# A change to a kernel

A Trainium2 kernel in raw Bass. Each change is traced through the code before it is run; then its result is given, and at the end why.

## The inputs

From the reference program:

~~~python
kernel_name = 'mk_conv_attn_hybrid_d2_conv_nchw384_bd3b13'
~~~

The reference program's inputs, by name, type and shape:

~~~text
x: float32 [8, 384, 32, 32]
L0_conv_norm_w: float32 [384]
L0_conv_in_proj_w: float32 [768, 384]
L0_conv_conv1d_w: float32 [384, 4]
L0_conv_conv1d_b: float32 [384]
L0_conv_x_proj_w: float32 [56, 384]
L0_conv_dt_proj_w: float32 [384, 24]
L0_conv_dt_proj_b: float32 [384]
L0_conv_A_log: float32 [384, 16]
L0_conv_D_param: float32 [384]
L0_conv_out_proj_w: float32 [384, 384]
L0_conv_scale_mod: float32 [1]
L0_conv_dw_w: float32 [384, 3, 3]
L0_conv_dw_b: float32 [384]
L0_conv_res_scale: float32 [1]
L1_attn_Wq: float32 [384, 384]
L1_attn_bq: float32 [384]
L1_attn_Wk: float32 [384, 384]
L1_attn_bk: float32 [384]
L1_attn_Wv: float32 [384, 384]
L1_attn_bv: float32 [384]
L1_attn_Wo: float32 [384, 384]
L1_attn_bo: float32 [384]
L1_ffn_c_fc_1: float32 [1536, 32]
L1_ffn_c_fc_2: float32 [1, 12]
L1_ffn_c_proj_1: float32 [32, 1536]
L1_ffn_c_proj_2: float32 [12, 1]
~~~

## The kernel

This version passes the check below. Parts that the changes do not touch are left out, as marked.

~~~python
from contextlib import ExitStack
import concourse.bass as bass
from concourse import mybir
F32 = mybir.dt.float32
BF16 = mybir.dt.bfloat16
ALU = mybir.AluOpType
ACT = mybir.ActivationFunctionType
AX = mybir.AxisListType.X
NB, C, HH, WW = 8, 384, 32, 32
L = HH * WW
KT = C // 128
HALF = L // 2
NS = 16
NTAP = 4
RANK = 24
NH, DH = 6, 64
QT = L // 128
FF = 1536
NF = FF // 128
KI = 32
WP = WW + 2
UP = L + 2 * (NTAP - 1)
ROWS = 2 * NS * KT
DROWS = NS * KT
VK = KT - 1
NG2 = 2 * NS
NHB = 5
YIN = 16 * 2 * NS
LAG = 2
(V_NW, V_CB, V_DTB, V_D, V_DWB, V_BQ, V_BK, V_BV, V_BO) = range(9)
V_CW, V_DW, V_A = 9, 13, 22
NV = V_A + NS
GROUPS = []
# ... lines 34 to 40 left out
NG = len(GROUPS)
# ... lines 42 to 59 left out
    out, at = [[] for _ in range(ROWS)], 0.0
    for kind, n, w in ITEMS:
# ... lines 62 to 64 left out
SLOTS = slots()
NEXT = ("next_square", "next_mean", "next_norm")
CROWDED = [n for n in range(1, NG + 1) if any({("values", n - 1), ("scores", n)} <= set(row) for row in SLOTS)]
# ... lines 68 to 71 left out
def hybrid_block(nc, x, chan, scal, k128, k32, w_in, w_x, w_dt, w_out, wq, wk, wv, wo, fc1, fc2, pr1, pr2, kept, bc_rows, out):
    with ExitStack() as ctx:
        def sb(name, shape, dt=F32):
            return ctx.enter_context(nc.sbuf_tensor(name, shape, dt))
        def sem(name):
            return ctx.enter_context(nc.semaphore(name))
        vec = sb("vec", [128, KT, NV])
# ... lines 79 to 83 left out
        rs_col, g_col, eps6, eps5, bq_s = tiny[:, 0:1], tiny[:, 1:2], tiny[:, 2:3], tiny[:, 3:4], tiny[:, 4:7]
        xp_w = sb("xp_w", [128, KT, 56])
        w_qp, w_ko, v_w = (sb(n, [128, KT, C]) for n in ("w_qp", "w_ko", "v_w"))
        q_w, op_w = w_qp, w_qp
# ... lines 88 to 95 left out
        stat = sb("stat", [128, 3, 4])
# ... lines 97 to 102 left out
        hb = [sb(f"hb{i}", [128, L]) for i in range(NHB)]
# ... lines 104 to 106 left out
        dtr = [narrow[32:32 + RANK, :], narrow[96:96 + RANK, :]]
        rr = narrow[64:64 + KI, :]
        fc_raw, fc_part = (t[:, 0:2, :].rearrange("p k t -> p (k t)")[:, 0:FF] for t in (zs, y))
        early = du_f[:, 0, 0:256]
        xa = sb("xa", [128, KT, L])
# ... lines 112 to 115 left out
        prob = sb("prob", [128, L])
# ... lines 117 to 125 left out
        gate = du_f
        soft = [[hb[0], hb[1], hb[2]], [tiled(area1)[:, k, :] for k in range(KT)]]
        uc = [uc_f, uc_b]
# ... lines 129 to 131 left out
        lnx_of = [xn1, xn2]
# ... lines 133 to 135 left out
        ctxk = xn_area[:, :].rearrange("p (j c) -> p j c", j=QT)
        hid = area0[:, 0:2 * FGRP * HALF].rearrange("p (s f t) -> p s f t", s=2, f=FGRP)
        pBC = [ctx.enter_context(nc.psum_tensor(f"pBC{i}", [128, L], F32)) for i in range(2)]
        pW = ctx.enter_context(nc.psum_tensor("pW", [128, 4, HALF], F32))
        bc_raw = [pt[64 * d:64 * d + 32, :] for d in range(2)]
# ... lines 141 to 147 left out
        pad_zero, sq_ready, ms_ready, ms_log, rstd_ready, xn_ready, ip_ready, ip_evac = (
            sem(n) for n in ("pad_zero", "sq_ready", "ms_ready", "ms_log", "rstd_ready", "xn_ready", "ip_ready",
                             "ip_evac"))
        dw_step, dwt_ready, dwp_step, sig_ready, loc_ready, xres_ready, cv_step, uc_ready = (
            sem(n) for n in ("dw_step", "dwt_ready", "dwp_step", "sig_ready", "loc_ready", "xres_ready",
                             "cv_step", "uc_ready"))
        xd_ready, xd_evac, yd_ready = (sem(n) for n in ("xd_ready", "xd_evac", "yd_ready"))
        dt_ready, relu_done, sp_abs, sp_exp, sp_ready, delta_ready, du_ready = (
            sem(n) for n in ("dt_ready", "relu_done", "sp_abs", "sp_exp", "sp_ready", "delta_ready", "du_ready"))
        da_ready, m1_done, scan_done, m2_done = (
            sem(n) for n in ("da_ready", "m1_done", "scan_done", "m2_done"))
        y_in = [sem(f"y_in{k}") for k in range(KT)]
        bc_out = [sem(f"bc_out{d}") for d in range(2)]
        b_in = [sem(f"b_in{i}") for i in range(2)]
        c_in = [sem(f"c_in{i}") for i in range(2)]
# ... lines 163 to 170 stand in the diff
        ct_ready, ct_evac, wo_ready, wo_add = (sem(n) for n in ("ct_ready", "ct_evac", "wo_ready", "wo_add"))
        xr_ready, xr_step, fc_ready, h_ready, r_done, r_evac, fo_ready, x2_ready = (
            sem(n) for n in ("xr_ready", "xr_step", "fc_ready", "h_ready", "r_done", "r_evac", "fo_ready",
                             "x2_ready"))
        LOG_EXP = "natural_log_exp_and_others"
        def at(per, b, n):
            v = b * per + n
            return max(v, 0) if isinstance(v, int) else v
        def alone(b):
            return isinstance(b, int) and b == NB
        def scores_bank(b, n):
# ... lines 182 to 187 stand in the diff
            iteration(0, True, False, True)
            with eng.Fori(1, NB - 1) as b:
                iteration(b, True, True, True)
            iteration(NB - 1, True, True, False)
            iteration(NB, False, True, False)
        def rows():
            return [(r, r // DROWS, r % DROWS // KT, r % KT) for r in range(ROWS)]
# ... lines 195 to 298 left out
        def _(pe):
            pe.wait_ge(consts_in, NCONST)
            rep = prob[0:12, C:2 * C]
            for k in range(KT):
                pe.matmul(pW[:, 0, k:k + 1], rep[:, 128 * k:128 * k + 128], small[0:12, 2:3], start=True, stop=True)
            pe.matmul(pW[0:KI, 1, 0:C], small[0:12, 3:4].broadcast_to([12, KI]), rep, start=True, stop=True)
            pe.wait_ge(prep_pool, 1)
            pe.matmul(pW[:, 2, 0:2], small[0:1, 32:33].broadcast_to([1, 128]), small[0:1, 0:2],
                      start=True, stop=True).then_inc(prep_pe, 1)
            pe.wait_ge(prep_dve, 1)
            def project(bank, w, cols, src, toks, done):
                for k in range(KT):
                    mm = pe.matmul(bank, w[:, k, cols], src[:, k, toks], start=(k == 0), stop=(k == KT - 1))
                mm.then_inc(done, 1)
            def in_project(b, part):
                if part == 0:
# ... lines 315 to 328 stand in the diff
                                       start=(k == 0), stop=(k == KT - 1))
                    mm.then_inc(ip_ready, 1)
            def average(bank, src, toks, done):
                for k in range(KT):
                    mm = pe.matmul(bank, ones_c, src[:, k, toks], start=(k == 0), stop=(k == KT - 1))
                mm.then_inc(done, 1)
# ... lines 335 to 342 stand in the diff
                for c in range(2):
                    mm = pe.matmul(dt_bank[g][:, c * HALF:(c + 1) * HALF], dt_w[d][:, 128 * k:128 * k + 128],
                                   dtr[d][:, c * HALF:(c + 1) * HALF], start=True, stop=True)
                mm.then_inc(dt_ready, 1)
            def scores(b, n):
                a, bank = b - 1, scores_bank(b, n)
                pe.wait_ge(pj_evac, at(NPJ, a, NPJ))
                if alone(b):
                    pe.wait_ge(m2_done, at(ROWS, a, ROWS))
                    if n >= 2:
                        pe.wait_ge(p_ready, at(NG, a, n - 1))
                elif n:
                    pe.wait_ge(p_ready, at(NG, a, n))
                for h, i, c0 in GROUPS[n]:
# ... lines 357 to 364 left out
                    mm = pe.matmul(bank[:, end - 128:end], ident_bf[:, :], causal_bf[:, :], start=False, stop=True)
                mm.then_inc(s_ready, 1)
            def transpose_prob(b, g):
                a = b - 1
                pe.wait_ge(p_ready, at(NG, a, g + 1))
                for half in range(2):
# ... lines 371 to 374 left out
                    for j in range(4):
                        mm = pe.transpose(prob_bank(b, half)[:, 128 * j:128 * j + 128],
                                          prob[:, half * HALF + 128 * j:half * HALF + 128 * j + 128], ident)
                    mm.then_inc(tr_ready, 1)
            def item(kind, n, b):
# ... lines 380 to 382 left out
                elif kind == "ln_mean":
                    for c in range(2):
                        if n == 0:
                            pe.wait_ge(xa_ready, at(6, a, 6))
                            pe.wait_ge(relu_done, at(6, latest(b), 6))
                            pe.wait_ge(sp_abs, at(6, latest(b), 6))
                        else:
                            pe.wait_ge(wo_add, at(6, a, 6))
                        average(pW[:, 2 * c, :], xa, slice(c * HALF, (c + 1) * HALF), ln_mean)
                elif kind == "ln_var":
                    for c in range(2):
                        pe.wait_ge(ln_sq, at(4, a, 2 * n + c + 1))
                        average(pW[:, 2 * c + 1, :], sq_of[n],
                                slice(c * HALF, (c + 1) * HALF), ln_var)
                elif kind == "proj":
                    if n == 0:
                        pe.wait_ge(q_in, at(16, a, 16))
                    elif n == 6:
# ... lines 401 to 408 stand in the diff
                    if n < 12:
                        m, c = n % 6 // 2, n % 2
                        project(bank, (q_w, k_w)[n // 6], slice(128 * m, 128 * m + 128), xn1,
                                slice(c * HALF, (c + 1) * HALF), pj_ready)
                    else:
                        j = n - 12
                        for k in range(KT):
                            mm = pe.matmul(bank[:, 0:C], xn1[:, k, 128 * j:128 * j + 128], v_w[:, k, :],
                                           start=(k == 0), stop=(k == KT - 1))
                        mm.then_inc(pj_ready, 1)
                elif kind == "scores" and alone(b):
# ... lines 420 to 429 left out
                elif kind == "values":
                    if n:
# ... lines 432 to 435 left out
                        for t, (h, i, c0) in enumerate(GROUPS[g]):
                            for j in range(i + 1):
                                mm = pe.matmul(pW[:, 3, DH * t:DH * t + DH], pt[:, c0 + 128 * j:c0 + 128 * j + 128],
                                               vtok[:, j, DH * h:DH * h + DH], start=(j == 0), stop=(j == i))
                        mm.then_inc(pv_done, 1)
                elif kind == "ctx_t":
                    m, c = n // 2, n % 2
                    pe.wait_ge(ctx_ready, at(NG, a, NG))
                    if n >= 4:
                        pe.wait_ge(ct_evac, at(6, a, n - 3))
                    for j in range(4):
                        mm = pe.transpose(pW[:, n % 4, 128 * j:128 * j + 128],
                                          ctxk[:, 4 * c + j, 128 * m:128 * m + 128], ident)
                    mm.then_inc(ct_ready, 1)
                elif kind == "wo":
# ... lines 451 to 453 left out
                    pe.wait_ge(ct_evac, at(6, a, 6))
                    if n >= 4:
                        pe.wait_ge(wo_add, at(6, a, n - 3))
# ... lines 457 to 464 stand in the diff
                                           xn2[:, k, c * HALF:(c + 1) * HALF], start=(k == 0), stop=(k == KT - 1))
                        mm.then_inc(xr_ready, 1)
                elif kind == "mlp":
                    c, q = n // (NFG + 1), n % (NFG + 1)
                    g = c * NFG + q
                    toks = slice(c * HALF, (c + 1) * HALF)
                    def hidden():
# ... lines 472 to 476 left out
                        for f in range(FGRP):
# ... lines 478 to 480 left out
                            mm = pe.matmul(pW[:, f, :], fc_bf[0:2 * KI, 128 * ft:128 * ft + 128],
# ... lines 482 to 485 left out
                    if q >= 1:
# ... lines 487 to 489 left out
                        for f in range(FGRP):
                            ft = FGRP * (q - 1) + f
                            mm = pe.matmul(pW[0:KI, 3, :], pr_w[:, ft, :], hid[:, (g - 1) % 2, f, :],
                                           start=(ft == 0), stop=(ft == NF - 1))
                        mm.then_inc(r_done, 1)
                elif kind == "mlp_out":
                    pe.wait_ge(r_evac, at(2, a, n + 1))
                    for m in range(KT):
                        mm = pe.matmul(pW[:, m, :], kout_w[:, 128 * m:128 * m + 128],
                                       rr[:, n * HALF:(n + 1) * HALF], start=True, stop=True)
                    mm.then_inc(fo_ready, 1)
                elif kind == "next_mean":
                    pe.wait_ge(x2_ready, at(2, b, 0))
                    pe.wait_ge(xd_evac, at(4, b + 1, 0))
                    pe.wait_ge(sq_ready, at(3, b + 1, 3))
                    for c in range(2):
                        average(pW[:, c, :], xsq, slice(c * HALF, (c + 1) * HALF), ms_ready)
            def iteration(b, layer0, layer1, more):
                if layer0:
# ... lines 509 to 526 stand in the diff
                    if more:
                        if not layer1:
                            item("next_mean", 0, b)
                        in_project(b + 1, 0)
                    for t in range(6):
                        m, c = t // 2, t % 2
                        if t == 0:
                            pe.wait_ge(yz_ready, at(3, b, 3))
                            pe.wait_ge(op_in, at(16, b, 16))
# ... lines 536 to 544 stand in the diff
                        item(kind, i, b)
            samples(pe, iteration)
        @block.scalar
        def _(act):
            act.wait_ge(consts_in, NCONST)
            act.wait_ge(prep_pool, 3)
            act.activation(vec[:, :, V_A:V_A + NS], vec[:, :, V_A:V_A + NS], ACT.Exp).then_inc(prep_act, 1)
            act.copy(ident_bf[:, :], ident)
            act.copy(causal_bf[:, :], early[:, 0:128]).then_inc(prep_act, 1)
# ... lines 554 to 564 stand in the diff
                act.wait_ge(dt_ready, at(6, b, 3 * d + k + 1))
                act.activation(soft[d][k][:, :], dt_bank[KT * d + k][:, :], ACT.Abs,
                               bias=vec[:, k, V_DTB:V_DTB + 1]).then_inc(sp_abs, 1)
            def soft_exp(b, d, k):
                act.wait_ge(sp_abs, at(6, b, 3 * d + k + 1))
                act.activation(soft[d][k][:, :], soft[d][k][:, :], ACT.Exp, scale=-1.0).then_inc(sp_exp, 1)
            def soft_log(b, d, k):
                act.wait_ge(sp_exp, at(6, b, 3 * d + k + 1))
                act.activation(soft[d][k][:, :], soft[d][k][:, :], ACT.Ln, bias=1.0).then_inc(sp_ready, 1)
            def decay(b, r):
                d, k = r // DROWS, r % KT
                n = r % DROWS // KT
                act.wait_ge(m2_done, at(ROWS, b, r - 1))
                if r % DROWS < KT:
                    act.wait_ge(delta_ready, at(6, b, 3 * d + k + 1))
                act.activation(pBC[r % 2][:, :], delta[d][:, k, :], ACT.Exp,
                               scale=vec[:, k, V_A + n:V_A + n + 1]).then_inc(da_ready, 1)
            def tap(b, j):
                if j == 0:
                    act.wait_ge(xn_ready, at(3, b, 3))
                    act.wait_ge(m1_done, at(ROWS, b, 0))
                    for k in range(KT):
                        act.wait_ge(y_in[k], at(YIN, b, 0))
# ... lines 588 to 597 stand in the diff
                    act.wait_ge(ip_ready, at(12, b, t + 1))
                    act.wait_ge(pad_zero, at(6, b, 6))
                    act.copy(up[:, m, NTAP - 1 + c * HALF:NTAP - 1 + (c + 1) * HALF], pW[:, t % 4, :])\
# ... lines 601 to 606 stand in the diff
                act.wait_ge(pj_evac, at(NPJ, a, NPJ))
                if h >= 2:
                    act.wait_ge(s_ready, at(NG, a, LAST[h - 2] + 1))
                act.copy(q_pad[h % 2][p0:p0 + DH, :], qT[p0:p0 + DH, h // 2, :]).then_inc(qp_ready, 1)
            def item(kind, n, b, early):
                a = b - 1
                if kind == "step_bc" and early:
                    narrow_copies(b, 1)
                elif kind == "step_in" and not early:
                    soft_abs(b, 1, n)
                    soft_exp(b, 1, n)
                    act.wait_ge(kept_out, at(16, b, 16))
                    act.activation(delta[1][:, n, :], dt_bank[KT + n][:, :], ACT.Relu,
                                   bias=vec[:, n, V_DTB:V_DTB + 1]).then_inc(relu_done, 1)
                elif kind == "step_log" and not early:
                    for k in range(KT):
                        soft_log(b, 1, k)
                elif kind == "ln_var" and early:
                    for c in range(2):
                        if n == 0:
                            act.wait_ge(du_ready, at(6, latest(b), 3))
                        act.wait_ge(ln_xc, at(4, a, 2 * n + c + 1))
                        toks = slice(c * HALF, (c + 1) * HALF)
                        act.activation(sq_of[n][:, :, toks], lnx_of[n][:, :, toks], ACT.Square).then_inc(ln_sq, 1)
                elif kind == "ln_scale" and early:
                    if n == 0:
                        act.wait_ge(bc_out[0], at(16, latest(b), 16))
# ... lines 634 to 645 stand in the diff
                    bank = pW[:, n % 4, :]
                    if n < 12:
                        m, c = n % 6 // 2, n % 2
                        toks = slice(c * HALF, (c + 1) * HALF)
                        if n >= 6:
                            act.wait_ge(delta_ready, at(6, latest(b), 6))
                        if n < 6:
                            ev = act.activation(qT[:, m, toks], bank, ACT.Identity, bias=bq_s[:, m:m + 1], scale=0.125)
                        else:
                            ev = act.activation(kT[:, m, toks], bank, ACT.Identity, bias=vec[:, m, V_BK:V_BK + 1])
                    else:
                        ev = act.copy(vtok[:, n - 12, :], bank[:, 0:C])
                    ev.then_inc(pj_evac, 1)
                elif kind == "scores" and early:
                    for h in range(NH):
                        if n == (max(0, FIRST[h] - 2) if h < 2 else LAST[h - 2] + 1):
                            pad_query(b, h)
                elif kind == "values" and early:
                    if n:
                        g = n - 1
                        for half in range(2):
                            act.wait_ge(tr_ready, at(2 * NG, a, 2 * g + half + 1))
                            if g:
                                act.wait_ge(pv_done, at(NG, a, g))
                            act.copy(pt[:, half * HALF:(half + 1) * HALF], prob_bank(b, half)).then_inc(pt_ready, 1)
                    if n < NG:
# ... lines 672 to 680 stand in the diff
                            st = 2 * (n % 2) + t
                            end = c0 + 128 * (i + 1)
# ... lines 683 to 688 stand in the diff
                    act.activation(ctxT[:, m, c * HALF:(c + 1) * HALF], pW[:, n % 4, :], ACT.Identity,
                                   bias=vec[:, m, V_BV:V_BV + 1]).then_inc(ct_evac, 1)
                elif kind == "mlp_in" and not early:
                    act.wait_ge(xr_ready, at(2, a, 2))
                    act.wait_ge(pv_done, at(NG, a, NG))
                    act.copy(xr_a, pS).then_inc(xr_step, 1)
                elif kind == "mlp" and not early:
                    c, q = n // (NFG + 1), n % (NFG + 1)
                    g = c * NFG + q
                    if q < NFG:
# ... lines 699 to 701 left out
                        act.activation(hid[:, g % 2, :, :], pW[:, 0:FGRP, :], ACT.Gelu).then_inc(h_ready, 1)
# ... lines 703 to 707 left out
                elif kind == "next_square" and early:
                    act.wait_ge(xn_in, at(16, b + 1, 16))
                    act.wait_ge(xr_ready, at(2, b, 0))
                    act.wait_ge(cv_step, at(24, b + 1, 0))
                    for k in range(KT):
                        act.activation(xsq[:, k, :], xnext[:, k, :], ACT.Square).then_inc(sq_ready, 1)
                elif kind == "next_mean" and not early:
                    act.wait_ge(ms_ready, at(2, b + 1, 2))
                    act.wait_ge(tr_ready, at(2 * NG, b, 0))
                    act.activation(rstd[:, :], pS, ACT.Ln, bias=eps6).then_inc(ms_log, 1)
                    act.wait_ge(ms_log, at(1, b + 1, 1))
                    act.activation(rstd[:, :], rstd[:, :], ACT.Exp, scale=-0.5).then_inc(rstd_ready, 1)
            def iteration(b, layer0, layer1, more):
                if layer0:
                    if isinstance(b, int) and b == 0:
                        act.preload_act_table_set(LOG_EXP)
# ... lines 724 to 755 stand in the diff
                            item(kind, i, b, True)
                        if r + 1 < ROWS:
                            decay(b, r + 1)
# ... lines 759 to 771 left out
        def _(dve):
# ... lines 773 to 799 left out
            def relu(b, k):
                dve.wait_ge(sp_abs, at(6, b, k + 1))
                dve.wait_ge(da_ready, at(ROWS, b, 0))
                dve.tensor_scalar(delta[0][:, k, :], dt_bank[k][:, :], vec[:, k, V_DTB:V_DTB + 1], 0.0,
                                  ALU.add, ALU.max).then_inc(relu_done, 1)
            def soft_sum(b, d, k):
                dve.wait_ge(relu_done, at(6, b, 3 * d + k + 1))
                dve.wait_ge(sp_ready, at(6, b, 3 * d + k + 1))
                dve.tensor_tensor(delta[d][:, k, :], delta[d][:, k, :], soft[d][k][:, :], ALU.add)\
                   .then_inc(delta_ready, 1)
            def times_u(b, d, k):
                dve.wait_ge(delta_ready, at(6, b, 3 * d + k + 1))
                if d == 0:
                    dve.wait_ge(m1_done, at(ROWS, b, 0))
                    dve.wait_ge(xres_ready, at(3, b, 3))
                else:
                    dve.wait_ge(yd_ready, at(6, b, 6))
                dve.tensor_tensor(du[d][:, k, :], delta[d][:, k, :], uc[d][:, k, :], ALU.mult).then_inc(du_ready, 1)
            def depthwise(b, lo, hi):
                for step in range(lo, hi):
                    j, k = step // VK, step % VK
                    win = xnp[:, k, j // 3:j // 3 + HH, j % 3:j % 3 + WW]
                    acc = gate[:, k, :].rearrange("p (h w) -> p h w", w=WW)
                    w = vec[:, k, V_DW + j:V_DW + j + 1]
                    if j == 0:
                        dve.wait_ge(xn_ready, at(3, b, k + 1))
                        dve.tensor_scalar(acc, win, w, vec[:, k, V_DWB:V_DWB + 1], ALU.mult, ALU.add)\
                           .then_inc(dw_step, 1)
                    else:
                        dve.wait_ge(dw_step, at(9 * VK, b, step - VK + 1))
                        dve.scalar_tensor_tensor(out=acc, in0=win, scalar=w, in1=acc, op0=ALU.mult,
                                                 op1=ALU.add).then_inc(dw_step, 1)
            def finish(b, t):
                m, c = t // 2, t % 2
                toks = slice(c * HALF, (c + 1) * HALF)
# ... lines 835 to 841 stand in the diff
                    d, j, k = step // 12, step % 12 // KT, step % KT
                    off = j if d == 0 else 2 * (NTAP - 1) - j
                    src, w = up[:, k, off:off + L], vec[:, k, V_CW + j:V_CW + j + 1]
                    if j == 0:
                        dve.wait_ge(ip_evac, at(12, b, 2 * k + 2))
                        dve.wait_ge(xn_ready, at(3, b, 3))
                        dve.wait_ge(m1_done, at(ROWS, b, 0))
                        dve.tensor_scalar(uc[d][:, k, :], src, w, None, ALU.mult).then_inc(cv_step, 1)
                    else:
                        dve.wait_ge(cv_step, at(24, b, step - 2))
                        dve.scalar_tensor_tensor(out=uc[d][:, k, :], in0=src, scalar=w, in1=uc[d][:, k, :],
                                                 op0=ALU.mult, op1=ALU.add).then_inc(cv_step, 1)
            def skip(b, d):
                for k in range(KT):
                    dve.wait_ge(uc_ready, at(6, b, 3 * d + k + 1))
                    dcol = vec[:, k, V_D:V_D + 1]
                    if d == 0:
                        dve.wait_ge(op_ready, at(6, b, 0))
                        dve.tensor_scalar(y[:, k, :], uc[0][:, k, :], dcol, None, ALU.mult).then_inc(yd_ready, 1)
                    else:
                        dve.wait_ge(yd_ready, at(6, b, k + 1))
                        dve.scalar_tensor_tensor(out=y[:, k, :], in0=uc[1][:, k, :], scalar=dcol,
                                                 in1=y[:, k, :], op0=ALU.mult, op1=ALU.add).then_inc(yd_ready, 1)
# ... lines 865 to 870 left out
            def output_row(b, r, n, k, d):
# ... lines 872 to 875 left out
                dve.tensor_tensor(hb[r % NHB][:, :], pBC[r % 2][:, :], c_row[g % 2][:, :], ALU.mult)\
                   .then_inc(m2_done, 1)
            def item(kind, n, b, early):
                a = b - 1
                if kind == "step_sum" and not early:
                    soft_sum(b, 1, n)
                    times_u(b, 1, n)
                elif kind == "ln_mean" and not early:
                    for c in range(2):
                        toks = slice(c * HALF, (c + 1) * HALF)
                        if n == 0:
                            dve.wait_ge(ip_ready, at(12, latest(b), 12))
                        dve.wait_ge(ln_mean, at(4, a, 2 * n + c + 1))
                        dve.tensor_tensor(lnx_of[n][:, :, toks], xa[:, :, toks],
# ... lines 890 to 900 stand in the diff
                        dve.wait_ge(p_ready, at(NG, a, n - 1))
                    for t, (h, i, c0) in enumerate(GROUPS[n]):
                        st = 2 * (n % 2) + t
                        mx = dve.tensor_reduce(stat[:, 0, st:st + 1], scores_bank(b, n)[:, c0:c0 + 128 * (i + 1)], AX, ALU.max,
                                               negate=True)
                    mx.then_inc(nmax_ready, 1)
                elif (kind == "scores" and early == (n not in CROWDED) and n >= 2
                      or kind == "values" and not early and n == NG):
# ... lines 909 to 921 stand in the diff
                    dve.wait_ge(wo_ready, at(6, a, n + 1))
                    dve.scalar_tensor_tensor(out=xa[:, m, toks], in0=pW[:, n % 4, :], scalar=vec[:, m, V_BO:V_BO + 1],
                                             in1=xa[:, m, toks], op0=ALU.add, op1=ALU.add).then_inc(wo_add, 1)
                elif kind == "mlp_in" and not early:
# ... lines 926 to 933 left out
                elif kind == "mlp_out" and not early:
                    toks = slice(n * HALF, (n + 1) * HALF)
# ... lines 936 to 938 left out
                elif kind == "next_norm" and early:
# ... lines 940 to 946 left out
                    for k in range(KT):
                        dve.scalar_tensor_tensor(out=xnp[:, k, 1:1 + HH, 1:1 + WW],
                                                 in0=xnext[:, k, :].rearrange("p (h w) -> p h w", w=WW),
                                                 scalar=vec[:, k, V_NW:V_NW + 1],
                                                 in1=rstd[:, :].rearrange("p (h w) -> p h w", w=WW),
                                                 op0=ALU.mult, op1=ALU.mult).then_inc(xn_ready, 1)
            def iteration(b, layer0, layer1, more):
# ... lines 954 to 982 stand in the diff
                        scan_row(b, r, n, k, d)
                        output_row(b, r, n, k, d)
                        for kind, i in beside(r, layer1, more):
# ... lines 986 to 997 left out
        def _(pool):
            pool.memset(small[0:1, 32:33], 1.0).then_inc(prep_pool, 1)
            pool.memset(narrow[:, :], 0.0).then_inc(prep_pool, 1)
            pool.memset(stat[:, :, :], 0.0).then_inc(prep_pool, 1)
            def item(kind, n, b):
                a = b - 1
                if (kind, n) == ("proj", 14):
                    pool.wait_ge(pj_ready, at(NPJ, a, 12))
                    pool.memset(q_pad[0], 0.0).then_inc(pad_e, 1)
# ... lines 1007 to 1018 stand in the diff
                    pool.wait_ge(b_in[g % 2], at(16 * NS, b, 16 * (g // 2 + 1)))
                if n == 0:
# ... lines 1021 to 1023 left out
                pool.tensor_tensor(hb[r % NHB][:, :], du[d][:, k, :], b_row[g % 2][:, :], ALU.mult)\
                    .then_inc(m1_done, 1)
            def sum_row(b, r):
                k = r % KT
                pool.wait_ge(m2_done, at(ROWS, b, r + 1))
# ... lines 1029 to 1032 left out
                pool.dma_start(y[:, k, :], hb[r % NHB][:, :], accum_op=ALU.add).then_inc(y_in[k], 16)
            def iteration(b, layer0, layer1, more):
                if layer0:
# ... lines 1036 to 1042 stand in the diff
                        pool.wait_ge(x_in, at(16, b, 16))
                        pool.tensor_tensor(xres[:, k, :], xres[:, k, :], gate[:, k, :], ALU.add).then_inc(xres_ready, 1)
                    for r, d, n, k in rows():
# ... lines 1046 to 1050 left out
                    for r in range(ROWS - LAG, ROWS):
                        sum_row(b, r)
                    for k in range(KT):
                        pool.wait_ge(y_in[k], at(YIN, b, YIN))
                        pool.wait_ge(ip_evac, at(12, b, 12))
# ... lines 1056 to 1080 left out
    at = {n[8:]: np.asarray(v) for n, v in inputs.items() if n.startswith("L1_attn_")}
# ... lines 1082 to 1112 left out
~~~

## The check

Each version is built for the chip and then run in the instruction-level simulator with its race detector on. The run must end, and the outputs must be finite and agree with the reference within bounds. A version can fail by a data race, a semaphore race, a deadlock, NaN or inf, wrong values, a read of memory that it has not written, or a refusal by the build. The simulator fills memory that was never written with NaN and refuses most reads of bytes that still belong to an earlier tile.

## Change 1, to the kernel above

~~~diff
--- before.py
+++ after.py
@@ -163,8 +163,8 @@
         q_in, k_in, v_in, op_in, o_in = (sem(n) for n in ("q_in", "k_in", "v_in", "op_in", "o_in"))
         pad_e, pad_o, qp_ready = (sem(n) for n in ("pad_e", "pad_o", "qp_ready"))
         yz_ready, op_ready, xa_ready = (sem(n) for n in ("yz_ready", "op_ready", "xa_ready"))
-        ln_mean, ln_xc, ln_sq, ln_var, ln_log, ln_rs, ln_xn, ln_xp = (
-            sem(n) for n in ("ln_mean", "ln_xc", "ln_sq", "ln_var", "ln_log", "ln_rs", "ln_xn", "ln_xp"))
+        ln_mean, ln_xc, ln_sq, ln_var, ln_log, ln_rs, ln_xn = (
+            sem(n) for n in ("ln_mean", "ln_xc", "ln_sq", "ln_var", "ln_log", "ln_rs", "ln_xn"))
         pj_ready, pj_evac, s_ready, nmax_ready, p_ready, tr_ready, pt_ready, pv_done, rinv_ready, ctx_ready = (
             sem(n) for n in ("pj_ready", "pj_evac", "s_ready", "nmax_ready", "p_ready", "tr_ready", "pt_ready",
                              "pv_done", "rinv_ready", "ctx_ready"))
@@ -182,6 +182,8 @@
             return pBC[0] if alone(b) and n % 2 else pS
         def prob_bank(b, half):
             return pBC[1][:, half * HALF:(half + 1) * HALF] if alone(b) else pW[:, 2 + half, :]
+        def out_bank(t):
+            return pBC[t // 2][:, t % 2 * HALF:(t % 2 + 1) * HALF] if t < 4 else pW[:, t - 4, :]
         def latest(b):
             return min(b, NB - 1) if isinstance(b, int) else b
         def samples(eng, iteration):
@@ -315,14 +317,15 @@
                     pe.wait_ge(xn_ready, at(3, b, 3))
                     pe.wait_ge(rstd_ready, at(1, b, 1))
                     pe.wait_ge(win_in, 16 if isinstance(b, int) else at(16, b, 0))
-                else:
-                    pe.wait_ge(xa_ready, at(6, b, 0))
                 for t in range(6 * part, 6 * part + 6):
                     m, c = t // 2, t % 2
                     if t % 6 >= 4:
                         pe.wait_ge(ip_evac, at(12, b, t - 3))
+                    elif t >= 8:
+                        pe.wait_ge(relu_done, at(6, b, 3))
+                        pe.wait_ge(sp_abs, at(6, b, 3))
                     elif t >= 6:
-                        pe.wait_ge(ip_evac, at(12, b, 6))
+                        pe.wait_ge(xd_evac, at(4, b, 2))
                     for k in range(KT):
                         mm = pe.matmul(pW[:, t % 4, :], ip_w[:, k, 128 * m:128 * m + 128],
                                        xnp[:, k, 1 + 16 * c:17 + 16 * c, 1:1 + WW],
@@ -335,8 +338,8 @@
             def step_size(b, d, k):
                 g = KT * d + k
                 pe.wait_ge(xd_evac, at(4, b, (1, 1, 2, 4, 4, 4)[g]))
-                if g < 2:
-                    pe.wait_ge(m2_done, at(ROWS, b, 0))
+                if g < 3:
+                    pe.wait_ge(xa_ready, at(6, b, 0))
                 if g >= 4:
                     pe.wait_ge(relu_done, at(6, b, g - 1))
                     pe.wait_ge(sp_abs, at(6, b, g - 1))
@@ -401,8 +404,7 @@
                         pe.wait_ge(k_in, at(16, a, 16))
                     elif n == 12:
                         pe.wait_ge(v_in, at(16, a, 16))
-                    pe.wait_ge(ln_xn, at(2, a, 1))
-                    pe.wait_ge(ln_xp, at(2, a, 1))
+                    pe.wait_ge(ln_xn, at(4, a, 2))
                     if n >= 4:
                         pe.wait_ge(pj_evac, at(NPJ, a, n - 3))
                     bank = pW[:, n % 4, :]
@@ -457,8 +459,7 @@
                     project(pW[:, n % 4, :], o_w, slice(128 * m, 128 * m + 128), ctxT,
                             slice(c * HALF, (c + 1) * HALF), wo_ready)
                 elif kind == "mlp_in":
-                    pe.wait_ge(ln_xn, at(2, a, 2))
-                    pe.wait_ge(ln_xp, at(2, a, 2))
+                    pe.wait_ge(ln_xn, at(4, a, 4))
                     for c in range(2):
                         for k in range(KT):
                             mm = pe.matmul(pW[:, c, :], kin_w[:, k, :],
@@ -509,18 +510,18 @@
                     if isinstance(b, int) and b == 0:
                         item("next_mean", 0, -1)
                         in_project(0, 0)
-                    in_project(b, 1)
-                    pe.wait_ge(ip_evac, at(12, b, 12))
                     for d in range(2):
+                        pe.wait_ge(ip_evac, at(12, b, 6 + 6 * d))
                         pe.wait_ge(uc_ready, at(6, b, 3 * d + 3))
                         for c in range(2):
                             for k in range(KT):
-                                mm = pe.matmul(pW[0:56, 2 * d + c, :], xp_w[:, k, :],
+                                mm = pe.matmul(pW[0:56, 2 - 2 * d + c, :], xp_w[:, k, :],
                                                uc[d][:, k, c * HALF:(c + 1) * HALF], start=(k == 0), stop=(k == KT - 1))
                         mm.then_inc(xd_ready, 1)
                         if d == 0:
                             for k in range(KT):
                                 step_size(b, 0, k)
+                            in_project(b, 1)
                     for r, d, n, k in rows():
                         for kind, i in beside(r, layer1, more):
                             item(kind, i, b)
@@ -536,9 +537,8 @@
                             pe.wait_ge(x2_ready, at(2, b, 0))
                             if more:
                                 pe.wait_ge(ip_evac, at(12, b + 1, 6))
-                        if t >= 4:
-                            pe.wait_ge(xa_ready, at(6, b, t - 3))
-                        project(pW[:, t % 4, :], op_w, slice(128 * m, 128 * m + 128), y,
+                            pe.wait_ge(m2_done, at(ROWS, b, ROWS))
+                        project(out_bank(t), op_w, slice(128 * m, 128 * m + 128), y,
                                 slice(c * HALF, (c + 1) * HALF), op_ready)
                 else:
                     for kind, i in ALONE:
@@ -554,11 +554,10 @@
             act.wait_ge(prep_dve, 1)
             def narrow_copies(b, d):
                 act.wait_ge(xd_ready, at(2, b, d + 1))
-                act.copy(dtr[d], pW[32:56, 2 * d:2 * d + 2, :].rearrange("p b t -> p (b t)")).then_inc(xd_evac, 1)
-                act.copy(bc_raw[d], pW[0:32, 2 * d:2 * d + 2, :].rearrange("p b t -> p (b t)")).then_inc(xd_evac, 1)
+                act.copy(dtr[d], pW[32:56, 2 - 2 * d:4 - 2 * d, :].rearrange("p b t -> p (b t)")).then_inc(xd_evac, 1)
+                act.copy(bc_raw[d], pW[0:32, 2 - 2 * d:4 - 2 * d, :].rearrange("p b t -> p (b t)")).then_inc(xd_evac, 1)
             def soft_abs(b, d, k):
                 if d == 0:
-                    act.wait_ge(dwp_step, at(8, b, 8))
                     act.wait_ge(delta_ready, at(6, b, 0))
                 else:
                     act.wait_ge(cv_step, at(24, b, 24))
@@ -588,10 +587,15 @@
                 if j > 2:
                     act.wait_ge(dwp_step, at(8, b, j - 2))
                 win = xnp[:, VK, j // 3:j // 3 + HH, j % 3:j % 3 + WW]
-                dst = gate[:, VK, :] if j == 0 else hb[j % 2][:, :]
+                dst = gate[:, VK, :] if j == 0 else hb[3 + j % 2][:, :]
                 act.activation(dst.rearrange("p (h w) -> p h w", w=WW), win, ACT.Identity,
                                bias=vec[:, VK, V_DWB:V_DWB + 1] if j == 0 else 0.0,
                                scale=vec[:, VK, V_DW + j:V_DW + j + 1]).then_inc(dwt_ready, 1)
+            def silu_u(b, d):
+                for k in range(KT):
+                    act.wait_ge(cv_step, at(24, b, 12 * d + 9 + k + 1))
+                    act.activation(uc[d][:, k, :], uc[d][:, k, :], ACT.Silu,
+                                   bias=vec[:, k, V_CB:V_CB + 1]).then_inc(uc_ready, 1)
             def copy_u(b):
                 for t in range(6):
                     m, c = t // 2, t % 2
@@ -601,6 +605,14 @@
                         .then_inc(ip_evac, 1)
                     if t >= 3:
                         tap(b, t - 3)
+            def scale_ctx(b, g):
+                a, st = b - 1, 2 * (g % 2)
+                act.wait_ge(rinv_ready, at(NG, a, g + 1))
+                act.wait_ge(pv_done, at(NG, a, g + 1))
+                for t, (h, i, c0) in enumerate(GROUPS[g]):
+                    cx = act.activation(ctxk[:, i, DH * h:DH * h + DH], pW[:, 3, DH * t:DH * t + DH], ACT.Identity,
+                                        scale=stat[:, 2, st + t:st + t + 1])
+                cx.then_inc(ctx_ready, 1)
             def pad_query(b, h):
                 a, p0 = b - 1, DH * (h % 2)
                 act.wait_ge(pad_o if h % 2 else pad_e, at(1, a, 1))
@@ -634,12 +646,10 @@
                         act.wait_ge(bc_out[1], at(16, latest(b), 16))
                     for c in range(2):
                         act.wait_ge(ln_var, at(4, a, 2 * n + c + 1))
-                        act.activation(prob[:, c * HALF:(c + 1) * HALF], pW[:, 2 * c + 1, :], ACT.Ln,
-                                       bias=eps5).then_inc(ln_log, 1)
+                        act.activation(pW[:, 2 * c + 1, :], pW[:, 2 * c + 1, :], ACT.Ln, bias=eps5).then_inc(ln_log, 1)
                     for c in range(2):
                         act.wait_ge(ln_log, at(4, a, 2 * n + c + 1))
-                        act.activation(prob[:, c * HALF:(c + 1) * HALF], prob[:, c * HALF:(c + 1) * HALF], ACT.Exp,
-                                       scale=-0.5).then_inc(ln_rs, 1)
+                        act.activation(pW[:, 2 * c + 1, :], pW[:, 2 * c + 1, :], ACT.Exp, scale=-0.5).then_inc(ln_rs, 1)
                 elif kind == "proj" and not early:
                     act.wait_ge(pj_ready, at(NPJ, a, n + 1))
                     act.wait_ge(ln_var, at(4, a, 2))
@@ -672,9 +682,6 @@
                         act.wait_ge(nmax_ready, at(NG, a, n + 1))
                         if n:
                             act.wait_ge(tr_ready, at(2 * NG, a, 2 * n))
-                        else:
-                            act.wait_ge(ln_xn, at(2, a, 1))
-                            act.wait_ge(ln_xp, at(2, a, 1))
                         if n >= 2:
                             act.wait_ge(ctx_ready, at(NG, a, n - 1))
                         for t, (h, i, c0) in enumerate(GROUPS[n]):
@@ -683,6 +690,10 @@
                             ex = act.activation(prob[:, c0:end], scores_bank(b, n)[:, c0:end], ACT.Exp, bias=stat[:, 0, st:st + 1],
                                                 accum_out=stat[:, 1, st:st + 1])
                         ex.then_inc(p_ready, 1)
+                elif kind == "scores" and not early and n >= 2:
+                    scale_ctx(b, n - 2)
+                elif kind == "values" and not early and n == NG:
+                    scale_ctx(b, NG - 1)
                 elif kind == "ctx_t" and not early:
                     m, c = n // 2, n % 2
                     act.wait_ge(ct_ready, at(6, a, n + 1))
@@ -724,32 +735,35 @@
                         item("next_square", 0, -1, True)
                         item("next_mean", 0, -1, False)
                         copy_u(0)
+                    tap(b, 3)
+                    tap(b, 4)
+                    silu_u(b, 0)
+                    tap(b, 5)
+                    tap(b, 6)
+                    narrow_copies(b, 0)
+                    tap(b, 7)
+                    tap(b, 8)
+                    act.preload_act_table_set(LOG_EXP)
+                    for k in range(KT):
+                        soft_abs(b, 0, k)
+                    for k in range(KT):
+                        soft_exp(b, 0, k)
+                    for k in range(KT):
+                        soft_log(b, 0, k)
+                    for k in range(KT):
+                        if k < VK:
+                            act.wait_ge(dw_step, at(9 * VK, b, 8 * VK + k + 1))
+                        else:
+                            act.wait_ge(dwp_step, at(8, b, 8))
+                        act.activation(gate[:, k, :], gate[:, k, :], ACT.Sigmoid).then_inc(sig_ready, 1)
                     for t in range(6, 12):
                         m, c = t // 2 - 3, t % 2
                         act.wait_ge(ip_ready, at(12, b, t + 1))
                         act.wait_ge(yz_ready, at(3, b, 0))
                         act.activation(zs[:, m, c * HALF:(c + 1) * HALF], pW[:, t % 4, :], ACT.Silu)\
                             .then_inc(ip_evac, 1)
-                        tap(b, t - 3)
-                    for d in range(2):
-                        for k in range(KT):
-                            act.wait_ge(cv_step, at(24, b, 12 * d + 9 + k + 1))
-                            act.activation(uc[d][:, k, :], uc[d][:, k, :], ACT.Silu,
-                                           bias=vec[:, k, V_CB:V_CB + 1]).then_inc(uc_ready, 1)
-                    narrow_copies(b, 0)
-                    for k in range(KT):
-                        if k < VK:
-                            act.wait_ge(dw_step, at(9 * VK, b, 8 * VK + k + 1))
-                        else:
-                            act.wait_ge(dwp_step, at(8, b, 8))
-                        act.activation(gate[:, k, :], gate[:, k, :], ACT.Sigmoid).then_inc(sig_ready, 1)
+                    silu_u(b, 1)
                     act.preload_act_table_set(LOG_EXP)
-                    for k in range(KT):
-                        soft_abs(b, 0, k)
-                    for k in range(KT):
-                        soft_exp(b, 0, k)
-                    for k in range(KT):
-                        soft_log(b, 0, k)
                     decay(b, 0)
                     for r, d, n, k in rows():
                         for kind, i in beside(r, layer1, more):
@@ -835,7 +849,7 @@
                 dve.wait_ge(op_ready, at(6, b, t + 1))
                 dve.wait_ge(kept_in, at(16, b, 16))
                 dve.wait_ge(out_dma, at(16, b, 0))
-                dve.scalar_tensor_tensor(out=xa[:, m, toks], in0=pW[:, t % 4, :], scalar=g_col,
+                dve.scalar_tensor_tensor(out=xa[:, m, toks], in0=out_bank(t), scalar=g_col,
                                          in1=xres[:, m, toks], op0=ALU.mult, op1=ALU.add).then_inc(xa_ready, 1)
             def causal(b, lo, hi):
                 for step in range(lo, hi):
@@ -890,11 +904,12 @@
                                           pW[:, 2 * c:2 * c + 1, :].broadcast_to([128, KT, HALF]),
                                           ALU.subtract).then_inc(ln_xc, 1)
                 elif kind == "ln_scale" and not early:
-                    toks = slice(0, HALF)
-                    dve.wait_ge(ln_rs, at(4, a, 2 * n + 1))
-                    dve.tensor_tensor(lnx_of[n][:, :, toks], lnx_of[n][:, :, toks],
-                                      prob[:, toks].unsqueeze(1).broadcast_to([128, KT, HALF]), ALU.mult)\
-                       .then_inc(ln_xn, 1)
+                    for c in range(2):
+                        toks = slice(c * HALF, (c + 1) * HALF)
+                        dve.wait_ge(ln_rs, at(4, a, 2 * n + c + 1))
+                        dve.tensor_tensor(lnx_of[n][:, :, toks], lnx_of[n][:, :, toks],
+                                          pW[:, 2 * c + 1:2 * c + 2, :].broadcast_to([128, KT, HALF]), ALU.mult)\
+                           .then_inc(ln_xn, 1)
                 elif kind == "values" and early and n < NG:
                     dve.wait_ge(s_ready, at(NG, a, n + 1))
                     if n >= 2:
@@ -909,13 +924,9 @@
                     g = n - 2 if kind == "scores" else n - 1
                     st, nt = 2 * (g % 2), len(GROUPS[g])
                     dve.wait_ge(p_ready, at(NG, a, g + 1))
+                    if g >= 2:
+                        dve.wait_ge(ctx_ready, at(NG, a, g - 1))
                     dve.reciprocal(stat[:, 2, st:st + nt], stat[:, 1, st:st + nt]).then_inc(rinv_ready, 1)
-                    dve.wait_ge(rinv_ready, at(NG, a, g + 1))
-                    dve.wait_ge(pv_done, at(NG, a, g + 1))
-                    for t, (h, i, c0) in enumerate(GROUPS[g]):
-                        cx = dve.tensor_scalar(ctxk[:, i, DH * h:DH * h + DH], pW[:, 3, DH * t:DH * t + DH],
-                                               stat[:, 2, st + t:st + t + 1], None, ALU.mult)
-                    cx.then_inc(ctx_ready, 1)
                 elif kind == "wo" and not early:
                     m, c = n // 2, n % 2
                     toks = slice(c * HALF, (c + 1) * HALF)
@@ -954,29 +965,26 @@
                 if layer0:
                     if isinstance(b, int) and b == 0:
                         item("next_norm", 0, -1, True)
-                    depthwise(b, 0, 16)
-                    for t in range(6):
-                        if not (isinstance(b, int) and b == 0):
+                    depthwise(b, 0, 8)
+                    causal(b, 0, 12)
+                    if not (isinstance(b, int) and b == 0):
+                        for t in range(6):
                             finish(b - 1, t)
-                        if t == 0:
-                            depthwise(b, 16, 18)
-                        else:
-                            causal(b, 2 * t - 2, 2 * t)
-                    causal(b, 10, 24)
-                    skip(b, 0)
-                    skip(b, 1)
+                    depthwise(b, 8, 18)
+                    for k in range(KT):
+                        relu(b, k)
+                    causal(b, 12, 24)
+                    for k in range(KT):
+                        soft_sum(b, 0, k)
                     for k in range(KT):
                         dve.wait_ge(sig_ready, at(3, b, k + 1))
                         acc = gate[:, k, :].rearrange("p (h w) -> p h w", w=WW)
                         dve.scalar_tensor_tensor(out=acc, in0=acc, scalar=rs_col, in1=xnp[:, k, 1:1 + HH, 1:1 + WW],
                                                  op0=ALU.mult, op1=ALU.mult).then_inc(loc_ready, 1)
-                    for k in range(KT):
-                        relu(b, k)
-                    for k in range(KT):
-                        soft_sum(b, 0, k)
-                        if k:
-                            times_u(b, 0, k - 1)
-                    times_u(b, 0, KT - 1)
+                    skip(b, 0)
+                    skip(b, 1)
+                    for k in range(KT):
+                        times_u(b, 0, k)
                     for r, d, n, k in rows():
                         for kind, i in beside(r, layer1, more):
                             item(kind, i, b, True)
@@ -1007,12 +1015,6 @@
                 elif (kind, n) == ("scores", 0):
                     pool.wait_ge(pj_ready, at(NPJ, a, NPJ))
                     pool.memset(q_pad[1], 0.0).then_inc(pad_o, 1)
-                elif kind == "ln_scale":
-                    toks = slice(HALF, L)
-                    pool.wait_ge(ln_rs, at(4, a, 2 * n + 2))
-                    pool.tensor_tensor(lnx_of[n][:, :, toks], lnx_of[n][:, :, toks],
-                                       prob[:, toks].unsqueeze(1).broadcast_to([128, KT, HALF]), ALU.mult)\
-                        .then_inc(ln_xp, 1)
             def input_row(b, r, n, k, d):
                 g = NS * d + n
                 if k == 0:
@@ -1036,7 +1038,7 @@
                     for j in range(1, 9):
                         pool.wait_ge(dwt_ready, at(9, b, j + 1))
                         pool.wait_ge(dwp_step, at(8, b, j - 1))
-                        pool.tensor_tensor(gate[:, VK, :], gate[:, VK, :], hb[j % 2][:, :], ALU.add)\
+                        pool.tensor_tensor(gate[:, VK, :], gate[:, VK, :], hb[3 + j % 2][:, :], ALU.add)\
                             .then_inc(dwp_step, 1)
                     for k in range(KT):
                         pool.wait_ge(loc_ready, at(3, b, k + 1))
~~~

### Trace

1. Hunks in order.
 - `ln_xp` goes; `ln_xn` stays.
 - `out_bank(t)`: `pBC[0]`/`pBC[1]` for t 0..3, `pW` banks 0, 1 for t 4, 5.
 - `in_project` part 1: new waits on `xd_evac`, `relu_done`, `sp_abs`.
 - `step_size`: g < 3 waits `xa_ready`.
 - `proj`, `mlp_in`: `ln_xn` at 4 per sample.
 - PE order: x-projection d=0 in banks 2, 3, step sizes, in-projection part 1, then x-projection d=1 in banks 0, 1.
 - Out-projection: `m2_done` at t = 0.
 - ACT: `narrow_copies` banks; `soft_abs` loses `dwp_step`; taps use `hb[3]`/`hb[4]`; `silu_u`; `scale_ctx` takes over from DVE.
 - LN scale stays in PSUM instead of `prob`; the score Exp loses the LN waits.
 - ACT and DVE prologues are reordered; Pool loses `ln_scale` and uses the new tap buffers.

2. Out-projection, sample b. The four `pBC` banks were last read by `output_row`. `pe.wait_ge(m2_done, at(ROWS, b, ROWS))` is 96(b+1), every output row, so they are free. Banks 0 and 1 were used by in-projection t = 0, 1, 4, 5 of b+1; `ip_evac` at 12(b+1)+6 covers them. Each t has its own region, so losing the `xa_ready` wait for t >= 4 frees nothing too early. `finish` reads through the same `out_bank`.

3. Who writes those banks next? `dt_bank` is defined in left-out lines. The old waits (g=2 on `xd_evac` 2, g=4 on relu 3, g=5 on relu 4) fit `pBC[0]`, `pBC[1]`, banks 0-1, 2-3, 0-1, 2-3. With that map, g = 0, 1, 2 overwrite exactly what `finish(b-1)` reads, and `xa_ready` at 6b is all six finishes. At b = 0 it is 0, and `ip_evac` 6 was already waited for.

4. `pW` through one sample. X-projection d=0 writes banks 2, 3 after `ip_evac` 6 and `uc_ready` 3. `narrow_copies(b,0)` reads `2 - 2*d:4 - 2*d` = 2:4. t=6, 7 write banks 2, 3 after `xd_evac` 4b+2, both copies. t=8, 9 write banks 0, 1 after relu 3 and abs 3, both readers of g=2. t=10 waits `ip_evac` 7, the evacuation of t=6; t=11 waits 8. X-projection d=1 writes 0, 1 after `ip_evac` 12; the copy reads 0:2. g=3 follows `xd_evac` 4 and the same `ip_evac` 12. No bank conflict found.

5. Prologue as a possible cycle. DVE: depthwise 0..7, causal 0..11 (needs `ip_evac` 6), finishes, depthwise 8..17, relu, causal 12..23, soft sums, gate, skips, `times_u`. ACT: taps 3, 4, `silu_u(b,0)` on `cv_step` 10..12, taps 5, 6, narrow copies, taps 7, 8, soft chain, sigmoid, zs, `silu_u(b,1)`.
 Tap 8 waits `dwp_step` 6, which needs tap 6: earlier on ACT. `xd_ready` 1 needs only `uc_ready` 3. PE step sizes need the finishes, which need the out-projection, earlier on PE. Soft abs feeds relu; sigmoid needs `dw_step` 17, 18, issued before relu. PE t=8 needs relu, which does not wait for zs. `cv_step` 24 precedes the soft sums on DVE. Skip d=1 needs `uc_ready` 6, and ACT reaches it after zs; PE t=10 needs only zs t=6. The chain runs through.

6. Tap buffers. Tap 0 waits `y_in[k]` at 512b, so the last y DMAs have left `hb`. Tap 3 reuses `hb[4]` after `dwp_step` 1, the add of tap 1; tap 8 reuses `hb[3]` after add 6. `soft[0]` is `hb[0]`, `hb[1]`, `hb[2]`, now disjoint from the taps, so dropping `dwp_step` 8 exposes nothing. Pool writes `hb[3]` in row 3, after its own tap adds.

7. Does the earlier relu overwrite something that causal 12..23 still reads? `soft_abs` for d=1 waits `cv_step` 24 before writing `area1`, which fits `up` lying there; nothing printed ties `delta[0]` to it. The buffer map is left out.

8. LN in PSUM. PE writes bank 2c+1 and `ln_var` orders Ln; `ln_log` orders Exp; `ln_rs` 2n+c+1 orders the DVE multiply. While DVE reads bank 1, ACT may run Exp on bank 3: another bank. The multiply has one PSUM input and an fp32 ScalarE PSUM write is legal under the Trainium skill's page on PSUM. `ln_xn` rises two per n: `proj` waits 4a+2, `mlp_in` 4a+4. Bank 1 is not rewritten by proj n=1 before that.

9. `prob` lost its full-width LN write. The transposes read all eight 128-column blocks. Are all written by Exp? The builder of `GROUPS` is left out. Six heads give 6 * 36 = 216 blocks, exactly 27 times 8; rows i and 6-i fill eight, i=7 fills eight, and the i=3 rows pair across heads. Two `stat` slots per group fit this. Full coverage is plausible, not proved. The old `prob` is safe from the new Exp, since ACT's last `pt` copy waited on the final `tr_ready`.

10. `scale_ctx`. It waits `rinv_ready` g+1 and `pv_done` g+1, reads bank 3 and writes `ctxk`. Its operands are legal: a PSUM input and a [128,1] SBUF scale. DVE's reciprocal g rewrites `stat[:, 2]` of g-2 after `ctx_ready` g-1, exactly g-2's scaling. `stat[:, 1]` is rewritten by Exp n after `ctx_ready` n-1, which implies reciprocal n-2. Both engines map scores n to n-2 and values `NG` to `NG`-1; the range in `CROWDED` reaches `NG`, which fits a scores item there covering `NG`-2.

11. Can ACT wait on itself? Exp n in early values n waits `ctx_ready` n-1, now incremented by ACT in non-early scores n. If scores n and values n share a row, the wait stands before its only increment: deadlock. `SLOTS` and the weights are left out. `CROWDED` asks only about values n-1 with scores n. In that row early values n-1 needs `ctx_ready` n-2, from scores n-1 in an earlier row; then decay, then the scaling of n-2. DVE's late reciprocal needs decay r, not r+1. That sharing runs; the other cannot be decided from the printed lines.

12. Weighing. Bank reuse, counts and the prologue close. The riskiest new access is PE's `pBC` out-projection against `output_row` and the next step sizes, closed by `pe.wait_ge(m2_done, at(ROWS, b, ROWS))` and `pe.wait_ge(xa_ready, at(6, b, 0))`. Left open are a shared row for scores n and values n (deadlock) and partial `prob` coverage (unwritten read), neither shown by printed code. The forecast is a pass.

Verdict before the run: it passes the check (chance of passing: 74 in 100).

### Result

The version deadlocked.

~~~text
DeadlockException: Deadlock detected!
simulate(): machine quiescent with 13 timeline(s) still parked — deadlock:
  Core 0: ACT waits for PE, PE waits for ACT.
  The program has branches, so an instruction said to be still to come may never run.
  Core 0: ACT is stuck at I-6605 (EventSemaphore, just before kernel.py:680): tr_ready (Sem174) is 43 and must be >= 44. PE I-1783 (Matmult, kernel.py:379) adds 1 on each pass of its loop, and PE is stuck in that loop at I-2502; 161 more instructions would add to it.
  Core 0: PE is stuck at I-2502 (Matmult, kernel.py:379): ctx_ready (Sem178) is 20 and must be >= 21. ACT I-6037 (Activation, kernel.py:613) adds 1 on each pass of its loop, and ACT is stuck in that loop at I-6605; 80 more instructions would add to it.
  Core 0: PL is stuck at I-12663 (EventSemaphore, just before kernel.py:1035): m2_done (Sem141) is 154 and must be >= 155. DVE I-9499 (TensorTensor, kernel.py:890) adds 1 on each pass of its loop, and DVE is stuck in that loop at I-10172; 191 more instructions would add to it.
  Core 0: DVE is stuck at I-10172 (EventSemaphore, just before kernel.py:883): da_ready (Sem138) is 154 and must be >= 155. 
~~~

## Trying a fix

Step 11 found the self-wait but called it undecidable. ACT at line 680 needs `tr_ready` 44 (g 21, half 1); PE's transpose needs `ctx_ready` 21, group 20's scaling, which the change put in late `scores` 22. Likely `values` 22 shares that row; scaling before the copies works under any row packing in which DVE's reciprocal for that group can run first.

~~~diff
--- before.py
+++ after.py
@@ -674,4 +674,6 @@
                     if n:
                         g = n - 1
+                        if g:
+                            scale_ctx(b, g - 1)
                         for half in range(2):
                             act.wait_ge(tr_ready, at(2 * NG, a, 2 * g + half + 1))
@@ -691,6 +693,4 @@
                                                 accum_out=stat[:, 1, st:st + 1])
                         ex.then_inc(p_ready, 1)
-                elif kind == "scores" and not early and n >= 2:
-                    scale_ctx(b, n - 2)
                 elif kind == "values" and not early and n == NG:
                     scale_ctx(b, NG - 1)
~~~

ACT now scales group n-2 at early `values` n, before the copies that need it and before its own Exp wait. `pv_done` n-1 was already awaited there. DVE's reciprocal, even if late in that row, needs only the decay already issued. Groups 0 to `NG`-2 are covered, and late `values` `NG` keeps the last. The risk is the left-out `ALONE` order, or a later fault that the deadlock hid. Chance of passing: 83 in 100.

The patched version passed the check.

The run confirms that the deadlock is gone and the outputs pass; the patched version was not run on a chip. The patch cures the fault and keeps scaling on ACT. It gives up the slot at `scores` n: scaling of n-2 now stands in early `values` n, which in a shared row comes before the late slot that it left. "works under any row packing" leans on left-out lines, since only one packing was run. The slot table and PE's wait inside the transposes are also left out: the messages show the cycle, while the shared row of `scores` 22 and `values` 22 is inferred. The DVE condition `early == (n not in CROWDED)` suggests another place for the scaling.

## Why change 1 failed

The rule, from the code and the message: an in-order queue must not wait, even through PE, for an increment that it issues later. Before the change `ctx_ready` was raised by DVE, another queue, so ACT could stand at its `pt` copy while the scaling ran.

A chip would hang too (not run): ScalarE's queue is strict FIFO, and the Trainium skill's page on debugging hangs lists unsatisfiable waits as a cause.

The trace in hindsight. Step 11 named the right pattern, "If scores n and values n share a row", and even the right count, `ctx_ready` n-1. It then treated the case as undecided, and step 12 weighed it towards a pass.

The printed evidence was the DVE condition `early == (n not in CROWDED)`. The old DVE code scaled early for uncrowded n, and the new ACT branch says only `not early`. A split kept for some n suggests that a uniformly late scaling may fail for them.

Step 10 compared only the index mapping, "Both engines map scores n to n-2", and missed that the phases differ. The block met first was PE's bank 3 transpose, not the Exp wait that step 11 cited.

Step 9's doubt, unwritten columns of `prob`, is no fault: the patched version leaves the score Exp and the transposes alone and passes.

To carry over. When work moves to another engine's in-order queue, check its early or late condition as well as its index. Then check that each wait in that queue that needs the moved increment, directly or through another engine, stands after the increment.
